# A change to a kernel

A Trainium2 kernel in raw Bass. Each change is traced through the code before it is run; then its result is given, and at the end why.

## The inputs

From the reference program:

~~~python
kernel_name = 'mk_prb_d1_jaxref_r8_21e11b'
~~~

The reference program's inputs, by name, type and shape:

~~~text
L0_attn_x: float32 [8, 512, 128]
L0_attn_Wq: float32 [128, 128]
L0_attn_Wk: float32 [128, 128]
L0_attn_Wv: float32 [128, 128]
L0_attn_Wb: float32 [16, 128]
L0_attn_bb: float32 [16]
L0_attn_Wo: float32 [128, 128]
L0_attn_bo: float32 [128]
L0_attn_scale: float32 [128]
L0_ffn_g1: float32 [128]
L0_ffn_g2: float32 [128]
L0_ffn_wq: float32 [128, 1024]
L0_ffn_wk: float32 [128, 256]
L0_ffn_wv: float32 [128, 256]
L0_ffn_wo: float32 [1024, 128]
L0_ffn_router_w: float32 [128, 8]
L0_ffn_router_b: float32 [8]
L0_ffn_w1: float32 [8, 128, 256]
L0_ffn_w2: float32 [8, 128, 256]
L0_ffn_w3: float32 [8, 256, 128]
~~~

## The kernel

This version passes the check below. Parts that the changes do not touch are left out, as marked.

~~~python
import concourse.bass as bass
from concourse import mybir
from contextlib import ExitStack
F32 = mybir.dt.float32
F32R = mybir.dt.float32r
I32 = mybir.dt.int32
BF16 = mybir.dt.bfloat16
U32 = mybir.dt.uint32
ALU = mybir.AluOpType
ACT = mybir.ActivationFunctionType
AX = mybir.AxisListType
B, T, D = 8, 512, 128
P = 128
NT = T // P
LH, LD = 16, 8
LV = LD + 1
HQ, HKV, HD = 16, 4, 64
G = HQ // HKV
E, HID = 8, 256
CAP = (B * T) // 8
SG = 4
NS = -(-(B * NT + E - 1) // SG) * SG
EPS = 1e-6
LN_EPS = 1e-5
CONST = [("ident", P), ("mask_qk", P), ("mask_kq", P), ("upto", P), ("ones", P), ("quad", G),
         ("diag", LH * LV), ("iota", E), ("less", E), ("steps", B * NT), ("tiles", NS),
         ("cos_l", T), ("sin_l", T), ("cos_s", T), ("sin_s", T)]
COFF = {}
# ... lines 29 to 32 left out
NCONST = _at
ROWS = [("bb", LH), ("bo", D), ("scale", D), ("g2", D), ("router_b", E)]
ROFF = {}
# ... lines 36 to 39 left out
NROWS = _at
def body_steps():
    side = {n: [] for n in range(HQ)}
    def put(n, at, *steps):
        side[n] += [(at, st) for st in steps]
    def project(n, at, kind, rel, i):
        put(n, at, (kind, rel, (i, 0)))
        put(n, at + 1, (kind, rel, (i, 1)))
        put(n, at + 2, (kind + "H", rel, i))
        put(n, at + 4, (kind + "L", rel, i))
# ... lines 50 to 52 left out
    put(0, 9, ("VP", 0, 0), ("VP", 0, 1))
    put(1, 2, ("WO", -1, 7))
    put(1, 6, ("H1", -1, 0), ("XR", 0, 0))
    put(2, 0, ("LN", 1, 0))
    put(2, 4, ("LM", 1, 0))
    put(3, 0, ("XN", 1, 0))
    put(3, 2, ("XG", 1, 0))
    put(3, 3, ("XH", 1, 0), ("WO", 0, 0))
    put(3, 4, ("XL", 1, 0))
    put(3, 5, ("BL", 1, 0))
# ... lines 63 to 67 left out
    for n, i in ((5, 1), (7, 2), (9, 3), (11, 4), (13, 5), (15, 6)):
        put(n, 3, ("WO", 0, i))
    put(5, 1, ("LP", 1, 0))
    put(5, 2, ("LP", 1, 1))
# ... lines 72 to 85 left out
    for n, at, c in ((9, 1, 0), (11, 1, 1), (13, 1, 2), (14, 3, 3)):
# ... lines 87 to 89 left out
        put(n + 1, 1, ("CO", 1, c))
        put(n + 1, 2, ("CU", 1, c))
    project(12, 0, "Q", 1, 4)
    project(12, 2, "K", 1, 2)
    project(14, 0, "Q", 1, 5)
    put(14, 6, ("YC", 0, 0))
    put(15, 4, ("LT", 1, 0))
    put(15, 6, ("LY", 1, 0))
    steps = []
    for n in range(HQ):
        m, r = (n + 4, 0) if n + 4 < HQ else (n + 4 - HQ, 1)
        main = [("M", r, (m, qt)) for qt in range(NT)] + [("S", 0, (n, i)) for i in range(3)]
        main.append(("V", 0, n - 1) if n else ("V", -1, HQ - 1))
        for at, st in enumerate(main):
            steps += [x for a, x in side[n] if a == at]
            steps.append(st)
        steps += [x for a, x in side[n] if a > len(main) - 1]
        if n % G == G - 1:
            steps.append(("T", 0, (n + 1) // G) if n + 1 < HQ else ("T", 1, 0))
    return steps
SIDE_DVE = ("Q", "K", "XN", "XG", "BL", "LP", "LB", "CS", "CO", "CU", "LY", "LG", "PC", "RK")
SIDE_ACT = ("T", "VP", "LV", "CK", "LT", "XF")
COUNTED = {
    "fill": SIDE_DVE + SIDE_ACT, "ed": SIDE_DVE, "ea": SIDE_ACT, "sc": ("M",), "mx": ("M",),
    "ex": ("S",), "p": ("S",), "pv": ("V",), "o": ("V",), "wo": ("WO",),
    "hi": ("XN", "XH", "QH", "KH"), "xl": ("XL",), "rot": ("QH", "KH"), "low": ("QL", "KL"),
    "var": ("LN", "LM", "H1", "LY"), "rstd": ("LN", "LM", "H1", "LY"), "norm": ("LN", "LM"),
    "xf": ("H1",), "res": ("XR",), "elu": ("EE",), "eluexp": ("EE",), "lphi": ("LE",), "zbe": ("BX",),
    "beta": ("BE",), "lin": ("LQ",), "qm": ("CQ",), "st": ("CU",), "ylp": ("YC",), "la": ("LY",),
    "oh": ("LG",), "dif": ("DX",), "dexp": ("DX",), "pick": ("PC",), "rk": ("RK",),
}
class Order:
    def __init__(self):
        full = body_steps()
        self.steps, self.at, self.total = {}, {}, {}
        for b in (-1, 0, 1, B - 1, B):
            mine = [st for st in full if 0 <= b + st[1] < B]
            self.steps[b] = mine
            self.at[b], self.total[b] = {}, {}
            for name, kinds in COUNTED.items():
                count = 0
                for kind, rel, i in mine:
                    if kind in kinds or f"{kind}{i}" in kinds:
                        count += 1
                        self.at[b][name, kind, rel, i] = count
                self.total[b][name] = count
    def base(self, b, body, name):
        t = {k: v[name] for k, v in self.total.items()}
        if body == -1:
            return 0
        if body == 0:
            return t[-1]
        if body == 1:
            return b * t[1] + (t[-1] + t[0] - t[1])
        done = t[-1] + t[0] + (B - 2) * t[1]
        return done if body == B - 1 else done + t[B - 1]
    def value(self, b, body, name, kind, rel, i):
        own = self.at[body].get((name, kind, rel, i))
        if own is not None:
            return self.base(b, body, name) + own
        before = {0: (-1,), 1: (0, 1), B - 1: (1,), B: (B - 1,), -1: ()}[body]
        back = [self.total[q][name] - self.at[q][name, kind, rel + 1, i] for q in before
                if (name, kind, rel + 1, i) in self.at[q]]
        if not back:
            return None
        assert len(back) == len(before), (name, kind, rel, i)
        return self.base(b, body, name) - min(back)
    def last(self, body, name, steps):
        b = 2 if body == 1 else body
        counts = [(self.value(b, body, name, *st), st) for st in steps if st is not None and st[0] in COUNTED[name]]
        counts = [c for c in counts if c[0] is not None]
        return max(counts, key=lambda c: c[0])[1] if counts else None
    def ring(self, body):
        fills = {b: [st for st in self.steps[b] if st[0] in SIDE_DVE + SIDE_ACT] for b in self.steps}
        assert len(fills[1]) % 2 == 0, {b: len(f) for b, f in fills.items()}
        before = {0: -1, 1: 1, B - 1: 1, B: B - 1}.get(body)
        start = self.base(1, body, "fill") % 2 if body != 1 else (len(fills[-1]) + len(fills[0])) % 2
        lead = [(k, r - 1, i) for k, r, i in fills[before][-2:]] if before is not None else [None, None]
        both = lead + fills[body]
        return {st: ((start + n) % 2, both[n]) for n, st in enumerate(fills[body])}
def attention_kernel(nc, x, w_lin, w_lout, w_att, w_out, w_up, w_down, w_router, g1, rows, consts, out):
    ctx = ExitStack()
    with ctx:
        def sb(name, shape, dt=F32):
            return ctx.enter_context(nc.sbuf_tensor(name, shape, dt))
        def sem(name):
            return ctx.enter_context(nc.semaphore(name))
# ... lines 177 to 179 left out
        wlout = sb("wlout", [P, D])
        wout = sb("wout", [P, HQ * HD // P, D])
        wrt = sb("wrt", [P, E])
        def const(name):
            a, w = COFF[name]
            return c_all[:, a:a + w]
        def row(name):
            a, w = ROFF[name]
            return rows_sb[:, a:a + w]
        ident_r = sb("ident_r", [P, G], F32R)
        cb = sb("cb", [P, 3 * P], BF16)
        ident_b, mask_qk_b, mask_kq_b = cb[:, 0:P], cb[:, P:2 * P], cb[:, 2 * P:3 * P]
        def pick_row(n, r):
            return ident_r[0:n, r:r + 1].to_broadcast([n, P])
        NW = 2 * HQ * HD + 4 * HKV * HD + HKV * HD
        watt_h = sb("watt_h", [P, NW], F32R)
# ... lines 196 to 217 left out
        qm = sb("qm", [P, 2, G, P])
        v9 = sb("v9", [P, NT, LH, LV])
        kt = sb("kt", [P, D])
        state = sb("state", [P, LH * LV])
        stt = sb("stt", [P, LH * LV])
        rden_l = sb("rden_l", [P, LH])
        h1 = sb("h1", [P, NT, D])
        at_l = h1
        atT = sb("atT", [P, T])
        yl = sb("yl", [P, NT, D])
        ylp = sb("ylp", [P, NT, D])
        r_m = am_area[:, 0:2 * T].rearrange("p (a t) -> p a t", a=2)
        bet = [am_area[:, i * T:(i + 1) * T].rearrange("p (n h d) -> p n h d", n=NT, h=LH) for i in (2, 3)]
        am = am_area[:, :].rearrange("p (h t) -> p h t", h=LH)
        kh = sb("kh", [P, HKV, T], F32R)
        klo = sb("klo", [P, HKV, T], F32R)
        qs = sb("qs", [P, HQ, T], F32R)
        v1 = sb("v1", [P, NT * HKV // 2, 3, HD])
        negm = sb("negm", [P, 2, NT, G])
        half = sb("half", [P, NT])
        negmT = sb("negmT", [G, 2, T], F32R)
        NPT = P * (NT * (NT + 1) // 2)
        pt = sb("pt", [P, 2, NPT])
        rden = sb("rden", [P, T])
        oT = sb("oT", [P, 2, T])
        xf = sb("xf", [P, NT, D])
        xfT = atT
        lg = sb("lg", [P, 2, NT, E])
        mx = sb("mx", [P, 2, NT])
        mi = sb("mi", [P, NT])
        eq = sb("eq", [P, NT, E])
        oh = sb("oh", [P, NT, 2, E])
        ohc = sb("ohc", [P, NT, 2, E])
        carry = sb("carry", [P, 2, E])
        pos = sb("pos", [P, NT, 2, E])
        em = sb("em", [P, NT, 2, E])
        emi = sb("emi", [P, NT, 2, E])
        tk = sb("tk", [P, 10, NT, 2])
        pick = sb("pick", [P, NT, E])
        pickc = sb("pickc", [P, NT, E])
        pcarry = sb("pcarry", [P, E])
        ob = ylp
        xf_all = sb("xf_all", [P, B * NT, D])
        pick_all = sb("pick_all", [P, B * NT, E])
        rank_all = sb("rank_all", [P, B * NT])
        share_all = sb("share_all", [P, B * NT])
        total = sb("total", [P, 4, E])
        slot_f = sb("slot_f", [P, B * NT])
        slot = sb("slot", [P, B * NT], U32)
# ... lines 267 to 281 left out
        sorted_x = nc.dram_tensor("sorted_x", (NS * P, D), F32).ap()
        sorted_y = nc.dram_tensor("sorted_y", (NS * P, D), F32).ap()
        partial = nc.dram_tensor("partial", (B, P, NT * D), F32).ap()
        bank = [ctx.enter_context(nc.psum_tensor(f"bank{i}", [P, 512], F32)) for i in range(8)]
# ... lines 286 to 293 left out
        s_ea = sem("s_ea")
        s_var = sem("s_var")
        s_rstd = sem("s_rstd")
        s_norm = sem("s_norm")
        s_res = sem("s_res")
        s_hi = sem("s_hi")
        s_xl = sem("s_xl")
        s_rot = sem("s_rot")
        s_low = sem("s_low")
        s_zbe = sem("s_zbe")
        s_beta = sem("s_beta")
        s_elu = sem("s_elu")
        s_eluexp = sem("s_eluexp")
        s_lphi = sem("s_lphi")
        s_lin = sem("s_lin")
        s_qm = sem("s_qm")
        s_st = sem("s_st")
        s_ylp = sem("s_ylp")
        s_la = sem("s_la")
        s_sc = sem("s_sc")
        s_mx = sem("s_mx")
        s_ex = sem("s_ex")
        s_p = sem("s_p")
        s_pv = sem("s_pv")
        s_o = sem("s_o")
        s_wo = sem("s_wo")
        s_xf = sem("s_xf")
        s_oh = sem("s_oh")
        s_dif = sem("s_dif")
        s_dexp = sem("s_dexp")
        s_pick = sem("s_pick")
        s_rk = sem("s_rk")
        s_chain = sem("s_chain")
        s_half = sem("s_half")
        s_setup = sem("s_setup")
        s_pe_end = sem("s_pe_end")
        s_act_end = sem("s_act_end")
        s_dve_end = sem("s_dve_end")
        s_zero = sem("s_zero")
        s_tot = sem("s_tot")
        s_slot = sem("s_slot")
        s_expert = sem("s_expert")
        s_scat = sem("s_scat")
        s_wexp = sem("s_wexp")
        s_xs = sem("s_xs")
        s_xst = sem("s_xst")
        s_xstc = sem("s_xstc")
        s_eup = sem("s_eup")
        s_ehc = sem("s_ehc")
        s_ehp = sem("s_ehp")
        s_ehg = sem("s_ehg")
        s_eht = sem("s_eht")
        s_ehtc = sem("s_ehtc")
        s_ey = sem("s_ey")
        s_ys = sem("s_ys")
        s_yst = sem("s_yst")
        s_ysfree = sem("s_ysfree")
        s_yg = [sem("s_yg0"), sem("s_yg1")]
        s_pin = sem("s_pin")
        s_fin = sem("s_fin")
        s_done = sem("s_done")
        block = ctx.enter_context(nc.Block())
        xv = x.rearrange("b (n p) d -> b p n d", p=P)
        sxv = sorted_x.rearrange("(i k p) d -> i p k d", k=SG, p=P)
        syv = sorted_y.rearrange("(i k p) d -> i p k d", k=SG, p=P)
        ov = out.rearrange("b (n p) d -> b p n d", p=P)
        NLOAD = 8
        CHAIN = 82
        order = Order()
        WQ, WQX, WK, WKX, WV = 0, 1024, 2048, 2560, 3072
        POFF = [sum(T - P * i for i in range(j)) for j in range(NT)]
        PIECES = [[0], [1], [2, 3]]
        PROJ = ["Q0", "K0", "Q1", "Q2", "K1", "Q3", "Q4", "K2", "Q5", "Q6", "K3", "Q7"]
        score_bank, exp_bank, out_bank, wo_bank, side_bank = bank[0:2], bank[2:4], bank[4], bank[5], bank[6:8]
        def bcast(ap, n):
            return ap.unsqueeze(2).to_broadcast([ap.shape[0], ap.shape[1], n])
        def tile(ap, n):
            return ap[:, n * P:(n + 1) * P]
        def when(eng, semaphore, value):
            if value is not None:
                eng.wait_ge(semaphore, value)
        def before(step, n, per_batch):
            k = step - n
            return (0, k) if k >= 0 else (-1, k + per_batch)
        def run_bodies(eng, body):
            body(-1, -1)
            body(0, 0)
            with eng.Fori(1, B - 1) as b:
                body(b, 1)
            body(B - 1, B - 1)
            body(B, B)
        @block.sync
        def _(sp):
            sp.dma_start(xt[:, :, :], xv[0]).then_inc(s_x, 16)
            sp.dma_start(c_all[:, :], consts).then_inc(s_load, 16)
            sp.dma_start(wlin[:, :], w_lin).then_inc(s_load, 16)
            sp.dma_start(watt[:, :], w_att).then_inc(s_load, 16)
            sp.dma_start(rows_sb[:, :], rows).then_inc(s_load, 16)
            sp.dma_start(g1_sb[:, :], g1).then_inc(s_load, 16)
            sp.dma_start(wlout[:, :], w_lout).then_inc(s_load, 16)
            sp.dma_start(wout[:, :, :], w_out.rearrange("(c p) n -> p c n", p=P)).then_inc(s_load, 16)
            sp.dma_start(wrt[:, :], w_router).then_inc(s_load, 16)
            for b in (1, 2):
                sp.wait_ge(s_la, b)
                sp.dma_start(xt[:, :, :], xv[b]).then_inc(s_x, 16)
            with sp.Fori(1, B - 2) as b:
                sp.wait_ge(s_rk, b)
                sp.dma_start(partial[b - 1], ob[:, :, :].rearrange("p n d -> p (n d)")).then_inc(s_out, 16)
                sp.wait_ge(s_out, 16 * b)
                sp.nop().then_inc(s_obfree, 1)
                sp.wait_ge(s_la, b + 2)
                sp.dma_start(xt[:, :, :], xv[b + 2]).then_inc(s_x, 16)
            for b in range(B - 2, B + 1):
                sp.wait_ge(s_rk, b)
                sp.dma_start(partial[b - 1], ob[:, :, :].rearrange("p n d -> p (n d)")).then_inc(s_out, 16)
                sp.wait_ge(s_out, 16 * b)
                sp.nop().then_inc(s_obfree, 1)
                if b == B - 2:
                    sp.wait_ge(s_la, B)
                    sp.wait_ge(s_low, B * (HKV + HQ // 2))
                    sp.dma_start(wup[:, :, :], w_up).then_inc(s_wexp, 16)
            sp.wait_ge(s_pe_end, 1)
            sp.dma_start(wdown[:, :, :, :], w_down.rearrange("e (c p) n -> p e c n", p=P)).then_inc(s_wexp, 16)
            sp.nop().then_inc(s_ysfree, 1)
            sp.wait_ge(s_scat, 16 * B * NT)
            sp.dma_start(xs[:, :, :], sxv[0]).then_inc(s_xs, 16)
            with sp.Fori(1, NS // SG) as i:
                sp.wait_ge(s_xst, i)
                sp.dma_start(xs[:, :, :], sxv[i]).then_inc(s_xs, 16)
                sp.wait_ge(s_ys, i)
                sp.dma_start(syv[i - 1], ys[:, :, :]).then_inc(s_yst, 16)
                sp.wait_ge(s_yst, 16 * i)
                sp.nop().then_inc(s_ysfree, 1)
            sp.wait_ge(s_ys, NS // SG)
            sp.dma_start(syv[NS // SG - 1], ys[:, :, :]).then_inc(s_yst, 16)
            sp.dma_start(ob[:, :, :].rearrange("p n d -> p (n d)"), partial[0]).then_inc(s_pin, 16)
            with sp.Fori(1, B) as i:
                sp.wait_ge(s_fin, i)
                sp.dma_start(ov[i - 1], ob[:, :, :]).then_inc(s_done, 16)
                sp.wait_ge(s_done, 16 * i)
                sp.dma_start(ob[:, :, :].rearrange("p n d -> p (n d)"), partial[i]).then_inc(s_pin, 16)
            sp.wait_ge(s_fin, B)
            sp.dma_start(ov[B - 1], ob[:, :, :]).then_inc(s_done, 16)
            sp.wait_ge(s_done, 16 * B)
        ROOTS = {"LN": (2, 3), "LM": (4, 5), "H1": (6, 7), "LY": (8, 9)}
        @block.gpsimd
        def _(pool):
            nc.gpsimd.memset(half[:, :], -0.5).then_inc(s_half, 1)
            pool.wait_ge(s_half, 1)
            nc.gpsimd.memset(ob_zero[:, :], 0.0).then_inc(s_half, 1)
            pool.wait_ge(s_half, 2)
            for i in range(NS // SG):
                pool.dma_start(sxv[i].rearrange("p k d -> p k d"),
                               ob_zero[:, :].unsqueeze(1).to_broadcast([P, SG, D])).then_inc(s_zero, 16)
            def body(b, which):
                for kind, rel, i in order.steps[which]:
                    if kind in ROOTS:
                        pool.wait_ge(s_var, order.value(b, which, "var", kind, rel, i))
                        a, o = ROOTS[kind]
                        nc.gpsimd.tensor_tensor(st[:, o, :], st[:, a, :], half[:, :], ALU.pow).then_inc(s_rstd, 1)
            run_bodies(pool, body)
            pool.wait_ge(s_zero, 16 * (NS // SG))
            pool.wait_ge(s_slot, 1)
            pool.wait_ge(s_act_end, 1)
            for t in range(B * NT):
                pool.indirect_dma_start(sorted_x[:, :], bass.IndirectOffsetOnAxis(ap=slot[:, t:t + 1], axis=0),
                                        xf_all[:, t, :], None).then_inc(s_scat, 16)
            pool.wait_ge(s_yst, 16 * (NS // SG))
            for i in range(B):
                if i >= 2:
                    pool.wait_ge(s_fin, i - 1)
                for n in range(NT):
                    t = i * NT + n
                    pool.indirect_dma_start(yg[i % 2][:, n, :], None, sorted_y[:, :],
                                            bass.IndirectOffsetOnAxis(ap=slot[:, t:t + 1], axis=0))\
                        .then_inc(s_yg[i % 2], 16)
        @block.tensor
        def _(pe):
            pe.wait_ge(s_const, 1)
            pe.wait_ge(s_load, 16 * NLOAD)
            def split_product(out_, lh, ll, rh, rl):
                nc.tensor.matmul(out_, lh, rh, start=True, stop=False)
                nc.tensor.matmul(out_, lh, rl, start=False, stop=False)
                return nc.tensor.matmul(out_, ll, rh, start=False, stop=True)
            def body(b, which):
                ring = order.ring(which)
                def at(name, kind, rel, i):
                    return order.value(b, which, name, kind, rel, i)
                for kind, rel, i in order.steps[which]:
                    if (kind, rel, i) in ring:
                        k, old = ring[kind, rel, i]
                        bk = side_bank[k]
                        by_dve = {"BL": ("XN", rel, 0), "LT": ("CO", rel, NT - 1)}.get(kind)
                        by_act = {"CO": ("LV", rel, 0), "CU": ("CK", rel, i), "LY": ("LT", rel, 0),
                                  "LG": ("XF", rel, 0)}.get(kind)
                        read = order.last(which, "ed", [by_dve, old])
                        if read is not None:
                            pe.wait_ge(s_ed, at("ed", *read))
                        read = order.last(which, "ea", [by_act, old])
                        if read is not None:
                            pe.wait_ge(s_ea, at("ea", *read))
                    if kind == "M":
                        n, qt = i
                        r, k = before(n * NT + qt, 2, HQ * NT)
                        when(pe, s_mx, at("mx", "M", rel + r, (k // NT, k % NT)))
                        if qt == 0:
                            parts = [("QL", rel, n // 2), ("KL", rel, n // G)]
                            pe.wait_ge(s_low, at("low", *order.last(which, "low", parts)))
                        w = (qt + 1) * P
                        bk = score_bank[qt % 2]
# ... lines 504 to 510 left out
                    elif kind == "S":
                        n, piece = i
                        h = n // G
                        if n % G == 0 and piece == 0:
                            pe.wait_ge(s_ea, at("ea", "T", rel, h))
                        r, k = before(n * 3 + piece, 2, HQ * 3)
                        when(pe, s_p, at("p", "S", rel + r, (k // 3, k % 3)))
                        js = PIECES[piece]
                        bk = exp_bank[(n * 3 + piece) % 2]
# ... lines 520 to 527 left out
                    elif kind == "V":
                        pe.wait_ge(s_p, at("p", "S", rel, (i, 2)))
                        if i == 0:
                            pe.wait_ge(s_ea, at("ea", "VP", rel, 1))
                        r, k = before(i, 1, HQ)
                        when(pe, s_o, at("o", "V", rel + r, k))
                        h = i // G
                        for j in range(NT):
                            block = v1[:, 2 * j + h // 2, h % 2:h % 2 + 2, :].rearrange("p a d -> p (a d)")
                            last = nc.tensor.matmul(out_bank[:, j * P:], block, pt[:, i % 2, POFF[j]:POFF[j] + T - P * j],
                                                    start=(j == 0), stop=(j == NT - 1), skip_group_check=True)
                        last.then_inc(s_pv, 1)
                    elif kind == "WO":
                        pe.wait_ge(s_o, at("o", "V", rel, 2 * i + 1))
                        if i == 0:
                            when(pe, s_xf, at("xf", "H1", rel - 1, 0))
                        for qt in range(NT):
                            last = nc.tensor.matmul(tile(wo_bank, qt), tile(oT[:, i % 2, :], qt), wout[:, i, :],
# ... lines 546 to 558 left out
                    elif kind == "LP":
                        w = slice(i * D, (i + 1) * D)
                        split_product(bk[:, :], wlin_h[:, w], wlin_l[:, w], xn_h[:, :], xn_l[:, :]).then_inc(s_fill, 1)
                    elif kind == "LV":
# ... lines 563 to 587 left out
                    elif kind == "CS":
                        c, q = i
                        pe.wait_ge(s_qm, at("qm", "CQ", rel, c))
                        r = slice(32 * q, 32 * q + 32)
                        nc.tensor.matmul(bk[:, :], kl[r, c * P:(c + 1) * P],
                                         qm[r, c % 2, :, :].rearrange("p g t -> p (g t)"),
# ... lines 594 to 607 left out
                    elif kind == "LT":
                        for n in range(NT):
                            last = nc.tensor.transpose(tile(bk, n), at_l[:, n, :], const("ident"))
                        last.then_inc(s_fill, 1)
                    elif kind == "LY":
                        for n in range(NT):
                            last = nc.tensor.matmul(tile(bk, n), tile(atT, n), wlout[:, :], start=True, stop=True)
# ... lines 615 to 666 left out
                        last.then_inc(s_eht, 1)
                for k in range(SG):
                    pe.wait_ge(s_ehtc, i * 2 + k // 2 + 1)
                    for c in range(2):
                        o = (k % 2) * HID + c * P
                        last = nc.tensor.matmul(tile(bank[7], k), eht[k // 2][:, o:o + P],
                                                wdown[:, bass.ds(es[k], 1), c, :].rearrange("p e n -> p (e n)"),
                                                start=(c == 0), stop=(c == 1))
                last.then_inc(s_ey, 1)
        @block.scalar
        def _(act):
            act.wait_ge(s_load, 16 * NLOAD)
            nc.scalar.activation(watt_h[:, :], watt[:, :], ACT.Copy)
            nc.scalar.activation(wlin_h[:, :], wlin[:, :], ACT.Copy).then_inc(s_wsplit, 1)
            def body(b, which):
                ring = order.ring(which)
                def at(name, kind, rel, i):
                    return order.value(b, which, name, kind, rel, i)
                def empty(dst, src, step):
                    act.wait_ge(s_fill, at("fill", *step))
                    nc.scalar.activation(dst, src, ACT.Copy).then_inc(s_ea, 1)
                for step in order.steps[which]:
                    kind, rel, i = step
                    bk = side_bank[ring[step][0]] if step in ring else None
                    if kind == "S":
                        n, piece = i
                        if piece == 0:
                            r, k = before(n, 2, HQ)
                            when(act, s_pv, at("pv", "V", rel + r, k))
                        act.wait_ge(s_ex, at("ex", *step))
                        js = PIECES[piece]
                        w = sum(T - P * j for j in js)
                        nc.scalar.activation(pt[:, n % 2, POFF[js[0]]:POFF[js[0]] + w],
                                             exp_bank[(n * 3 + piece) % 2][:, 0:w], ACT.Exp,
                                             scale=HD ** -0.5).then_inc(s_p, 1)
                    elif kind == "T":
                        empty(negmT[:, i % 2, :], bk[0:G, :], step)
                    elif kind == "VP":
                        empty(v1[:, 4 * i:4 * i + 4, 0:3:2, :], bk[:, :].rearrange("p (m h d) -> p m h d", m=4, h=2), step)
                    elif kind == "LV":
                        empty(v9[:, :, :, 0:LD], bk[:, :].rearrange("p (n h d) -> p n h d", n=NT, h=LH), step)
                    elif kind == "CK":
                        empty(kt[:, :], bk[:, 0:P], step)
                    elif kind == "LT":
                        empty(atT[:, :], bk[:, :], step)
                    elif kind == "XF":
                        act.wait_ge(s_fill, at("fill", *step))
                        nc.scalar.activation(xfT[:, :], bk[:, :], ACT.Copy)
                        nc.scalar.activation(xf_all[:, bass.ds(b * NT - NT, NT), :], xf[:, :, :], ACT.Copy)\
                            .then_inc(s_ea, 1)
                    elif kind == "XN":
                        act.wait_ge(s_fill, at("fill", *step))
                        nc.scalar.activation(xn_h[:, :], bk[:, :], ACT.Copy).then_inc(s_hi, 1)
                    elif kind == "XH":
                        act.wait_ge(s_ed, at("ed", "XG", rel, 0))
                        nc.scalar.activation(xg_h[:, :], xgt[:, :], ACT.Copy).then_inc(s_hi, 1)
                    elif kind == "KH":
                        act.wait_ge(s_rot, at("rot", *step))
                        nc.scalar.activation(kh[:, i, :], rot[:, PROJ.index(f"K{i}") % 2, :], ACT.Copy).then_inc(s_hi, 1)
                    elif kind == "QH":
                        act.wait_ge(s_rot, at("rot", *step))
                        src = rot[:, PROJ.index(f"Q{i}") % 2, :]
                        nc.scalar.activation(qs[0:HD, 2 * i, :], src[0:HD, :], ACT.Copy)
                        nc.scalar.activation(qs[HD:P, 2 * i + 1, :], src[HD:P, :], ACT.Copy).then_inc(s_hi, 1)
                    elif kind == "BX":
                        act.wait_ge(s_ed, at("ed", "BL", rel, 0))
                        nc.scalar.activation(zb[:, 1], zb[:, 0], ACT.Exp, scale=-1.0).then_inc(s_zbe, 1)
                    elif kind == "EE":
                        act.wait_ge(s_elu, at("elu", *step))
                        nc.scalar.activation(r_m[:, i, :], r_m[:, i, :], ACT.Exp).then_inc(s_eluexp, 1)
                    elif kind == "DX":
                        act.wait_ge(s_dif, at("dif", *step))
                        nc.scalar.activation(tk[:, 0, :, 1], tk[:, 0, :, 0], ACT.Exp).then_inc(s_dexp, 1)
            run_bodies(act, body)
            act.nop().then_inc(s_act_end, 1)
            with act.Fori(0, NS // SG) as i:
                act.wait_ge(s_xst, i + 1)
                nc.scalar.activation(xsT[:, :, :], bank[0][:, :].rearrange("p (k t) -> p k t", k=SG), ACT.Copy)\
                    .then_inc(s_xstc, 1)
                for k in range(SG):
                    act.wait_ge(s_eup, i * SG + k + 1)
                    nc.scalar.activation(ehc[:, k, :], bank[1 + k][:, 0:HID], ACT.Copy).then_inc(s_ehc, 1)
                for k in range(SG):
                    act.wait_ge(s_ehp, i * SG + k + 1)
                    nc.scalar.activation(ehg[:, k, :], ehp[:, k, :], ACT.Gelu).then_inc(s_ehg, 1)
                act.wait_ge(s_ey, i + 1)
                act.wait_ge(s_ysfree, i + 1)
                nc.scalar.activation(ys[:, :, :], bank[7][:, :].rearrange("p (k d) -> p k d", k=SG), ACT.Copy)\
                    .then_inc(s_ys, 1)
        @block.vector
        def _(dve):
            v = nc.vector
            links = [0]
            def setup(ins):
                links[0] += 1
                ins.then_inc(s_setup, 1)
                dve.wait_ge(s_setup, links[0])
# ... lines 764 to 774 left out
            def body(b, which):
                ring = order.ring(which)
                count = [0]
                base = b * CHAIN + chain_before[which] - CHAIN if which == 1 else chain_before[which]
                def at(name, kind, rel, i):
                    return order.value(b, which, name, kind, rel, i)
                def link(ins):
                    count[0] += 1
                    ins.then_inc(s_chain, 1)
                    dve.wait_ge(s_chain, base + count[0])
                def filled(step):
                    dve.wait_ge(s_fill, at("fill", *step))
                def emptied(ins, step):
                    ins.then_inc(s_ed, 1)
                    dve.wait_ge(s_ed, at("ed", *step))
                def mean_square(src, step, eps):
                    link(v.tensor_tensor(sq[:, :, :], src, src, ALU.mult))
                    link(v.tensor_reduce(st[:, 0, :], sq[:, :, :], AX.X, ALU.add))
                    v.tensor_scalar(st[:, ROOTS[step[0]][0], :], st[:, 0, :], 1.0 / D, eps, ALU.mult, ALU.add)\
                        .then_inc(s_var, 1)
                    dve.wait_ge(s_rstd, at("rstd", *step))
                    return bcast(st[:, ROOTS[step[0]][1], :], D)
                own = (s_o, at("o", "V", -1, HQ - 2))
                if own[1] is None and at("la", "LY", 0, 0) is not None:
                    own = (s_la, at("la", "LY", 0, 0))
                elif own[1] is None:
                    own = (s_setup, 1)
                for step in order.steps[which]:
                    kind, rel, i = step
                    bk = side_bank[ring[step][0]] if step in ring else None
                    if kind == "M":
                        n, qt = i
                        h = n // G
                        if n % G == 0 and qt == 0:
                            r, k = before(h, 2, HKV)
                            when(dve, s_fill, at("fill", "T", rel + r, k))
                        dve.wait_ge(s_sc, at("sc", *step))
                        v.tensor_reduce(negm[:, h % 2, qt, n % G:n % G + 1], score_bank[qt % 2][:, 0:(qt + 1) * P],
                                        AX.X, ALU.max, negate=True).then_inc(s_mx, 1)
                        continue
                    if kind in ("V", "H1", "XR", "LN", "LM", "XN", "XG", "XL", "BL", "BE", "LP", "LE", "LB", "LQ", "CQ",
                                "CS", "CO", "CU", "YC", "LY", "LG", "PC", "RK", "Q", "QL", "K", "KL"):
                        dve.wait_ge(*own)
                    if kind == "V":
                        if i % 2 == 0:
                            r, k = before(i // 2, 2, HQ // 2)
                            when(dve, s_wo, at("wo", "WO", rel + r, k))
                        dve.wait_ge(s_pv, at("pv", *step))
                        num, den = (slice(0, HD), slice(HD, P)) if (i // G) % 2 == 0 else (slice(HD, P), slice(0, HD))
                        link(v.reciprocal(rden[num, :], out_bank[den, :]))
                        v.tensor_tensor(oT[(i % 2) * HD:(i % 2 + 1) * HD, (i // 2) % 2, :], out_bank[num, :],
                                        rden[num, :], ALU.mult).then_inc(s_o, 1)
                        own = (s_o, at("o", *step))
                    elif kind == "LN":
                        dve.wait_ge(s_x, 16 * b + 16 * (rel + 1))
                        link(v.tensor_reduce(st[:, 0, :], xt[:, :, :], AX.X, ALU.add))
                        link(v.tensor_scalar(st[:, 1, :], st[:, 0, :], 1.0 / D, None, ALU.mult))
                        link(v.tensor_tensor(xn[:, :, :], xt[:, :, :], bcast(st[:, 1, :], D), ALU.subtract))
                        root = mean_square(xn[:, :, :], step, LN_EPS)
                        v.tensor_tensor(xn[:, :, :], xn[:, :, :], root, ALU.mult).then_inc(s_norm, 1)
                        own = (s_norm, at("norm", *step))
                    elif kind == "LM":
                        root = mean_square(xn[:, :, :], step, EPS)
                        v.tensor_tensor(xg[:, :, :], xn[:, :, :], root, ALU.mult).then_inc(s_norm, 1)
                        own = (s_norm, at("norm", *step))
                    elif kind == "XR":
                        v.tensor_copy(xres[:, :, :], xn[:, :, :]).then_inc(s_res, 1)
                        own = (s_res, at("res", *step))
                    elif kind == "XN":
                        filled(step)
                        dve.wait_ge(s_hi, at("hi", *step))
                        v.tensor_tensor(xn_l[:, :], bk[:, :], xn_h[:, :], ALU.subtract).then_inc(s_ed, 1)
                        own = (s_ed, at("ed", *step))
                    elif kind == "XG":
# ... lines 849 to 855 left out
                    elif kind == "BL":
                        filled(step)
                        v.tensor_tensor(zb[:, 0], bk[:, 0:NT * LH].rearrange("p (n h) -> p n h", n=NT),
                                        row("bb").unsqueeze(1).to_broadcast([P, NT, LH]), ALU.add).then_inc(s_ed, 1)
                        own = (s_ed, at("ed", *step))
                    elif kind == "BE":
                        dve.wait_ge(s_zbe, at("zbe", "BX", rel, 0))
                        link(v.tensor_scalar(zb[:, 2], zb[:, 1], 1.0, None, ALU.add))
                        link(v.reciprocal(zb[:, 3], zb[:, 2]))
                        link(v.tensor_scalar(zb[:, 0], zb[:, 3], 0.8, 0.999, ALU.max, ALU.min))
                        link(v.reciprocal(zb[:, 1], zb[:, 0]))
                        for k in range(2):
                            last = v.tensor_copy(bet[k], zb[:, k].unsqueeze(3).to_broadcast([P, NT, LH, LD]))
                        last.then_inc(s_beta, 1)
                        own = (s_beta, at("beta", *step))
                    elif kind == "LP":
                        filled(step)
                        k = i // 2
                        if i % 2 == 0:
                            v.tensor_tensor(r_a[:, k, :], bk[:, :], const("cos_l"), ALU.mult).then_inc(s_ed, 1)
                            own = (s_ed, at("ed", *step))
                        else:
                            emptied(v.tensor_tensor(r_sin[:, :], bk[:, :], const("sin_l"), ALU.mult), step)
                            link(v.tensor_tensor(r_a[:, k, :], r_a[:, k, :], r_sin[:, :], ALU.add))
# ... lines 880 to 886 left out
                    elif kind == "LB":
                        filled(step)
                        for c in range(NT):
                            t = slice(c * P, (c + 1) * P)
                            last = v.tensor_tensor_scan(dec[:, i, t], bk[:, t], const("ones"), 1.0, ALU.mult, ALU.mult)
                        last.then_inc(s_ed, 1)
# ... lines 893 to 904 left out
                    elif kind == "CS":
                        filled(step)
                        c, q = i
                        v.tensor_tensor(am[:, 4 * q:4 * q + 4, :], bk[:, :].rearrange("p (g t) -> p g t", g=4),
                                        const("upto").unsqueeze(1).to_broadcast([P, G, P]), ALU.mult).then_inc(s_ed, 1)
                        own = (s_ed, at("ed", *step))
                    elif kind == "CO":
                        filled(step)
                        acc = bk[:, 0:LH * LV].rearrange("p (h e) -> p h e", h=LH)
                        link(v.tensor_scalar(rden_l[:, :], acc[:, :, LD:LV].rearrange("p h e -> p (h e)"), EPS, None,
                                             ALU.add))
                        link(v.reciprocal(rden_l[:, :], rden_l[:, :]))
                        v.tensor_tensor(at_l[:, i, :].rearrange("p (h d) -> p h d", h=LH), acc[:, :, 0:LD],
                                        bcast(rden_l[:, :], LD), ALU.mult).then_inc(s_ed, 1)
# ... lines 919 to 926 left out
                    elif kind == "YC":
                        if which != 0:
                            dve.wait_ge(s_obfree, b)
                        v.tensor_copy(ylp[:, :, :], yl[:, :, :]).then_inc(s_ylp, 1)
                        own = (s_ylp, at("ylp", *step))
                    elif kind == "LY":
                        filled(step)
                        emptied(v.tensor_tensor(yl[:, :, :], xn[:, :, :], bk[:, :].rearrange("p (n d) -> p n d", n=NT),
                                                ALU.add), step)
                        link(v.tensor_tensor(yl[:, :, :], yl[:, :, :],
                                             row("bo").unsqueeze(1).to_broadcast([P, NT, D]), ALU.add))
                        root = mean_square(yl[:, :, :], step, EPS)
                        link(v.tensor_tensor(yl[:, :, :], yl[:, :, :], root, ALU.mult))
# ... lines 940 to 943 left out
                    elif kind == "H1":
                        dve.wait_ge(s_wo, at("wo", "WO", rel, HQ // 2 - 1))
                        link(v.tensor_tensor(h1[:, :, :], xres[:, :, :],
                                             wo_bank[:, :].rearrange("p (n d) -> p n d", n=NT), ALU.add))
# ... lines 948 to 1081 left out
def _rope(width, t):
    import numpy as np
    inv = (1.0 / (np.float32(10000.0) ** (np.arange(0, width, 2, dtype=np.float32) / np.float32(width))))
    ang = np.arange(t, dtype=np.float32)[:, None] * inv.astype(np.float32)[None, :]
    ang = np.concatenate([ang, ang], axis=1)
    sign = np.concatenate([-np.ones(width // 2), np.ones(width // 2)]).astype(np.float32)
    cos, sin = np.cos(ang), np.sin(ang) * sign
    return np.tile(cos.T, (P // width, 1)), np.tile(sin.T, (P // width, 1))
def constants():
# ... lines 1091 to 1100 left out
    c["iota"] = np.tile(np.arange(E), (P, 1))
    c["less"] = c["iota"] - E
    c["steps"] = np.tile(np.arange(B * NT) * P, (P, 1))
    c["tiles"] = np.tile(np.arange(NS), (P, 1))
# ... lines 1105 to 1107 left out
def kernel(**inputs):
# ... lines 1109 to 1112 left out
    def exchanged(w, width):
        w = w.reshape(w.shape[0], -1, 2, width // 2)
        return w[:, :, ::-1, :].reshape(w.shape[0], -1)
# ... lines 1116 to 1123 left out
    arrays = {
        "x": g["L0_attn_x"], "w_lin": w_lin, "w_lout": g["L0_attn_Wo"].T, "w_att": w_att, "w_out": w_out,
        "w_up": w_up, "w_down": g["L0_ffn_w3"], "w_router": g["L0_ffn_router_w"],
        "g1": g["L0_ffn_g1"].reshape(D, 1), "rows": np.tile(rows[None, :], (P, 1)), "consts": constants(),
# ... lines 1128 to 1130 left out
    args = [nc.dram_tensor(k, v.shape, mybir.dt.from_np(v.dtype), kind="ExternalInput").ap() for k, v in arrays.items()]
    args.append(nc.dram_tensor("out", (B, T, D), F32, kind="ExternalOutput").ap())
# ... lines 1133 to 1135 left out
~~~

## The check

Each version is built for the chip and then run in the instruction-level simulator with its race detector on. The run must end, and the outputs must be finite and agree with the reference within bounds. A version can fail by a data race, a semaphore race, a deadlock, NaN or inf, wrong values, a read of memory that it has not written, or a refusal by the build. The simulator fills memory that was never written with NaN and refuses most reads of bytes that still belong to an earlier tile.

## Change 1, to the kernel above

~~~diff
--- before.py
+++ after.py
@@ -111,7 +111,7 @@
 SIDE_ACT = ("T", "VP", "LV", "CK", "LT", "XF")
 COUNTED = {
     "fill": SIDE_DVE + SIDE_ACT, "ed": SIDE_DVE, "ea": SIDE_ACT, "sc": ("M",), "mx": ("M",),
-    "ex": ("S",), "p": ("S",), "pv": ("V",), "o": ("V",), "wo": ("WO",),
+    "ex": ("S",), "p": ("S",), "pv": ("V",), "den": ("V",), "rec": ("V",), "o": ("V",), "wo": ("WO",),
     "hi": ("XN", "XH", "QH", "KH"), "xl": ("XL",), "rot": ("QH", "KH"), "low": ("QL", "KL"),
     "var": ("LN", "LM", "H1", "LY"), "rstd": ("LN", "LM", "H1", "LY"), "norm": ("LN", "LM"),
     "xf": ("H1",), "res": ("XR",), "elu": ("EE",), "eluexp": ("EE",), "lphi": ("LE",), "zbe": ("BX",),
@@ -239,6 +239,7 @@
         NPT = P * (NT * (NT + 1) // 2)
         pt = sb("pt", [P, 2, NPT])
         rden = sb("rden", [P, T])
+        minus = sb("minus", [P, 1])
         oT = sb("oT", [P, 2, T])
         xf = sb("xf", [P, NT, D])
         xfT = atT
@@ -315,6 +316,8 @@
         s_ex = sem("s_ex")
         s_p = sem("s_p")
         s_pv = sem("s_pv")
+        s_den = sem("s_den")
+        s_rec = sem("s_rec")
         s_o = sem("s_o")
         s_wo = sem("s_wo")
         s_xf = sem("s_xf")
@@ -358,7 +361,7 @@
         syv = sorted_y.rearrange("(i k p) d -> i p k d", k=SG, p=P)
         ov = out.rearrange("b (n p) d -> b p n d", p=P)
         NLOAD = 8
-        CHAIN = 82
+        CHAIN = 66
         order = Order()
         WQ, WQX, WK, WKX, WV = 0, 1024, 2048, 2560, 3072
         POFF = [sum(T - P * i for i in range(j)) for j in range(NT)]
@@ -369,6 +372,9 @@
             return ap.unsqueeze(2).to_broadcast([ap.shape[0], ap.shape[1], n])
         def tile(ap, n):
             return ap[:, n * P:(n + 1) * P]
+        def rows_of(n):
+            first, second = slice(0, HD), slice(HD, P)
+            return (first, second) if (n // G) % 2 == 0 else (second, first)
         def when(eng, semaphore, value):
             if value is not None:
                 eng.wait_ge(semaphore, value)
@@ -440,15 +446,30 @@
         def _(pool):
             nc.gpsimd.memset(half[:, :], -0.5).then_inc(s_half, 1)
             pool.wait_ge(s_half, 1)
+            nc.gpsimd.memset(minus[:, :], -1.0)
             nc.gpsimd.memset(ob_zero[:, :], 0.0).then_inc(s_half, 1)
             pool.wait_ge(s_half, 2)
             for i in range(NS // SG):
                 pool.dma_start(sxv[i].rearrange("p k d -> p k d"),
                                ob_zero[:, :].unsqueeze(1).to_broadcast([P, SG, D])).then_inc(s_zero, 16)
             def body(b, which):
+                def at(name, kind, rel, i):
+                    return order.value(b, which, name, kind, rel, i)
+                own = (s_rec, at("rec", "V", -1, HQ - 2))
+                if own[1] is None:
+                    own = (s_rstd, at("rstd", "LY", 0, 0))
                 for kind, rel, i in order.steps[which]:
+                    if kind == "V":
+                        when(pool, *own)
+                        own = (s_rec, at("rec", kind, rel, i))
+                        pool.wait_ge(s_den, at("den", kind, rel, i))
+                        num = rows_of(i)[0]
+                        nc.gpsimd.tensor_tensor(rden[num, :], rden[num, :], minus[num, :].to_broadcast([HD, T]), ALU.pow)\
+                            .then_inc(s_rec, 1)
                     if kind in ROOTS:
-                        pool.wait_ge(s_var, order.value(b, which, "var", kind, rel, i))
+                        when(pool, *own)
+                        own = (s_rstd, at("rstd", kind, rel, i))
+                        pool.wait_ge(s_var, at("var", kind, rel, i))
                         a, o = ROOTS[kind]
                         nc.gpsimd.tensor_tensor(st[:, o, :], st[:, a, :], half[:, :], ALU.pow).then_inc(s_rstd, 1)
             run_bodies(pool, body)
@@ -688,7 +709,11 @@
                 for step in order.steps[which]:
                     kind, rel, i = step
                     bk = side_bank[ring[step][0]] if step in ring else None
-                    if kind == "S":
+                    if kind == "V":
+                        act.wait_ge(s_pv, at("pv", *step))
+                        num, den = rows_of(i)
+                        nc.scalar.activation(rden[num, :], out_bank[den, :], ACT.Copy).then_inc(s_den, 1)
+                    elif kind == "S":
                         n, piece = i
                         if piece == 0:
                             r, k = before(n, 2, HQ)
@@ -819,9 +844,8 @@
                         if i % 2 == 0:
                             r, k = before(i // 2, 2, HQ // 2)
                             when(dve, s_wo, at("wo", "WO", rel + r, k))
-                        dve.wait_ge(s_pv, at("pv", *step))
-                        num, den = (slice(0, HD), slice(HD, P)) if (i // G) % 2 == 0 else (slice(HD, P), slice(0, HD))
-                        link(v.reciprocal(rden[num, :], out_bank[den, :]))
+                        dve.wait_ge(s_rec, at("rec", *step))
+                        num = rows_of(i)[0]
                         v.tensor_tensor(oT[(i % 2) * HD:(i % 2 + 1) * HD, (i // 2) % 2, :], out_bank[num, :],
                                         rden[num, :], ALU.mult).then_inc(s_o, 1)
                         own = (s_o, at("o", *step))
~~~

### Trace

**1. Hunks in order.**
- `COUNTED`: adds `"den": ("V",), "rec": ("V",)`.
- `minus = sb("minus", [P, 1])`: 4 bytes per partition of SBUF.
- Two new semaphores, `s_den` and `s_rec`.
- `CHAIN = 82` becomes 66; it enters the `s_chain` wait values in the loop body.
- `rows_of(n)` returns the pair of 64-partition slices (num, den).
- gpsimd: fills `minus`, gains an in-place power on `rden[num, :]` per V step, and an `own` wait before V and root steps.
- scalar: per V step copies `out_bank[den, :]` (bank 4) into `rden[num, :]`.
- vector: V loses its `s_pv` wait and its linked reciprocal, and waits on `s_rec`.

**2. Counting of V.** The test `kind in kinds` matches only the kind `V`, so `den` and `rec` count the same steps as `pv` and `o`. Body -1 keeps only rel 1 steps, hence 0 V. Body 0 drops `("V", -1, 15)`: 15. Body 1 and body 7 have 16 each. Body 8 has only `("V", -1, 15)`: 1. The sum is 15 + 6·16 + 16 + 1 = 128 = 8·16. In body 0, V 0 waits for 1 and V 14 for 15. In the loop at b = 1 the base is 15, so V(-1, 15) waits for 16. At b = 4 the base is 63, and that V waits for 64. Body 8 waits for 128. Each of scalar, gpsimd and vector handles every V step once, so waits and increments agree.

**3. Chain constant.** The removed `link(v.reciprocal(...))` was one link per V. A loop body holds 16 V steps, and 82 - 16 = 66. `base = b * CHAIN + chain_before[which] - CHAIN` therefore steps by the true count if 82 was true before. The lines that fill `chain_before` are left out (764 to 774 and after 948); whether they count or list numbers cannot be seen. No printed line lists per-body numbers.

**4. The chain for one V step, i = 0 in body 0.** PE increments `s_pv` to 1. Scalar waits `act.wait_ge(s_pv, at("pv", *step))`, copies partitions 64-127 of bank 4 to `rden[0:64]`, and raises `s_den` to 1. Gpsimd waits for it, computes `rden ** minus`, and raises `s_rec`. Vector waits `s_rec`, multiplies `out_bank[0:64]` by `rden[0:64]`, and raises `s_o`. Vector's lost `s_pv` wait is covered: `s_rec` 1 implies `s_den` 1, which implies `s_pv` 1. The scalar and vector reads of bank 4 cannot coincide, because the second follows the first through gpsimd.

**5. Can the next copy overwrite `rden` before it is read?** For i = 1, num is again 0:64. PE at V 1 executes `when(pe, s_o, at("o", "V", rel + r, k))` with k = 0, so its matmuls start only after the multiply of V 0. Scalar's copy waits for the resulting `s_pv` 2. At i = 4 num becomes 64:128 and the copy reads partitions 0-63; the same chain holds. At the body border V(-1, 15) waits on V 14, and V 0 on `before(0, 1, 16)` = (-1, 15). The same `s_o` wait keeps PE's writes to bank 4 behind both reads. The overwrite suspicion is closed by that wait.

**6. Operand legality.** Scalar may read PSUM and write SBUF. The input starts at partition 64 and the output at 0, or the reverse; the Trainium skill describes each operand as having its own start address, and the earlier vector reciprocal shifted likewise. Gpsimd touches only `rden` and `minus`, both SBUF, as the skill's PSUM page demands. All its operands start at the same partition, shape [64, 512], with `minus` repeated by step 0. `ALU.pow` on gpsimd already serves the roots. The multiply has one PSUM tensor input and one in SBUF. The sum in the den rows is of exponentials, so it is positive and the power -1 is its reciprocal; `rows_of` gives exactly the old slices.

**7. Is `minus` written before its first read?** `memset(minus)` carries no increment. The next gpsimd instruction, `memset(ob_zero).then_inc(s_half, 1)`, does, and gpsimd waits for 2. Could the second memset complete with the first unfinished? The Trainium skill's GPSIMD page warns that consecutive Pool instructions do not synchronise the eight cores with each other. However, each core takes instructions in order and serves its own 16 partitions, and an instruction completes only when all cores have finished. The completed `ob_zero` memset thus has every core past `minus`. The power also reads each partition on the core that wrote it, so even an unsynchronised core would see its own bytes. `s_half` still totals 2.

**8. Gpsimd's `own` waits.** Body -1: V(-1, 14) and LY(0, 0) both give None, and `when` skips. Body 0: body -1 has no rel 0 V, so the first is None; LY(1, 0) of body -1 supplies the `s_rstd` value. Loop body: both bodies 0 and 1 contain `("V", 0, 14)`, and no V follows it there, so `min(back)` is 0 and the wait is for the base, 15 at b = 1. The assertion on lengths holds with 2 and 2. Body 8 likewise finds it in body 7. Every value is one gpsimd itself has already issued, so no wait is for the future. In a body with both, LY sits before index 6 of n = 15 and V 14 at index 7, so the last instruction named is right.

**9. Deadlock.** PE, scalar, gpsimd and vector walk the same step list. At `("V", 0, i)`, which stands at n = i + 1, PE waits for S(i, 2), issued at n = i, and for V i - 1. Scalar has finished S(i, 2) before it reaches V i; its S at n waits on V n - 2, an earlier step. Gpsimd before V can be held by roots of earlier steps, whose `s_var` comes from vector at those earlier steps, and by earlier V steps, whose `s_den` comes from scalar at those steps. Vector at V holds for gpsimd at the same step; its `s_wo` wait names a WO two pairs back. No printed wait at a step names a later step, so no cycle forms.

**10. Removed waits and neighbours on vector.** The multiply still follows `dve.wait_ge(*own)` and the `s_wo` guard on `oT`. The link's wait protected only the reciprocal's result, now covered by `s_rec`. Unwaited M reductions write `negm`, untouched by V. On scalar the neighbours of the copy write `pt` or side buffers, disjoint from `rden`.

**11. Weighing.** The printed code shows no fault. The riskiest new access is scalar's overwrite of `rden[num, :]`, closed by PE's `when(pe, s_o, ...)` before V. Residual doubt lies in `chain_before`, whose lines are unseen, and in the unmarked `minus` memset under the race detector. The forecast is a pass.

Verdict before the run: it passes the check (chance of passing: 80 in 100).

### Result

The version passed the check.

## Why change 1 passed

A near version failed with a data race:

~~~text
RaceCondition: Serialization hazard (Pool instruction with Q7 core 4 reading SBUF partitions 64-79 then Pool instruction with Q7 core 0 reading SBUF partitions 64-79): the earlier instruction is Pool instruction #38 and engine Pool is only synchronized with Pool instructions through #37 when the current instruction issues; two Q7 cores both reading, or both writing, the same 16 SBUF partitions at the same time can corrupt data and hang the Pool engine (seen on trn2 hardware). Make the Pool engine wait for the earlier instruction's completion before it issues the current one.
Earlier instruction:
[cut]
~~~

From that version to this one:

~~~diff
--- before.py
+++ after.py
@@ -454,12 +454,21 @@
                                ob_zero[:, :].unsqueeze(1).to_broadcast([P, SG, D])).then_inc(s_zero, 16)
             def body(b, which):
+                def at(name, kind, rel, i):
+                    return order.value(b, which, name, kind, rel, i)
+                own = (s_rec, at("rec", "V", -1, HQ - 2))
+                if own[1] is None:
+                    own = (s_rstd, at("rstd", "LY", 0, 0))
                 for kind, rel, i in order.steps[which]:
                     if kind == "V":
-                        pool.wait_ge(s_den, order.value(b, which, "den", kind, rel, i))
+                        when(pool, *own)
+                        own = (s_rec, at("rec", kind, rel, i))
+                        pool.wait_ge(s_den, at("den", kind, rel, i))
                         num = rows_of(i)[0]
                         nc.gpsimd.tensor_tensor(rden[num, :], rden[num, :], minus[num, :].to_broadcast([HD, T]), ALU.pow)\
                             .then_inc(s_rec, 1)
                     if kind in ROOTS:
-                        pool.wait_ge(s_var, order.value(b, which, "var", kind, rel, i))
+                        when(pool, *own)
+                        own = (s_rstd, at("rstd", kind, rel, i))
+                        pool.wait_ge(s_var, at("var", kind, rel, i))
                         a, o = ROOTS[kind]
                         nc.gpsimd.tensor_tensor(st[:, o, :], st[:, a, :], half[:, :], ALU.pow).then_inc(s_rstd, 1)
~~~

It could most easily have broken on gpsimd. `rows_of` makes the power's operands start at partition 64 for V 4 to 7 and 12 to 15, while the root powers on `st` and `half` start at 0 and span 128 partitions. The settled rule is that Pool cores count from the operand's start, so core 4 reads partitions 64-79 in a root power and core 0 reads them in such a V power. The message supplies the ban: two cores must not both read, or both write, the same 16 partitions unless Pool waits in between.

`when(pool, *own)` keeps this right. After a root, `own` holds that root's `s_rstd` value; after a V, its `s_rec` value.

The near version lacked exactly these lines, and its message gives the order core 4, then core 0. The pair is not named. Likely it is LY, then V 14 at n = 15. V 14's wait on `s_den` leads through `s_pv` back to `s_o` of V 13, which vector signals before it waits on LY's `s_rstd`. No other printed wait orders the two. Before the change, every Pool power started at partition 0.

On a chip. No chip run of this version is shown, and a pass in the simulator leaves that open.

The trace in hindsight. Step 8 decided it: it checked the `own` values, though never why the wait is needed.
Step 7 is false: "The power also reads each partition on the core that wrote it". For V 4, `minus[64:80]` is read by core 0, but the memset starting at 0 wrote it with core 4. Its other reason, the completed `ob_zero` memset and `s_half` 2, stands.
Step 11 ranked scalar's overwrite as "the riskiest new access"; the near run shows the Pool start partitions were the risk.
Step 3 rested on left-out `chain_before` lines. The pass settles that doubt and the unmarked memset, for the simulator.

To carry over. When a Pool compute instruction is added whose operands start at another partition than its neighbours on that engine, map cores to partitions for both and check that Pool waits for the earlier one's completion.
